# A change to a kernel

A Trainium2 kernel in raw Bass. Each change is traced through the code before it is run; then its result is given, and at the end why.

## The inputs

From the reference program:

~~~python
kernel_name = 'mk_decoder_postln_d1_seqx_r2_0a5fe8'
~~~

The reference program's inputs, by name, type and shape:

~~~text
x: float32 [16, 256, 512]
ctx_1024: float32 [16, 256, 512]
L0_attn_norm_w: float32 [512]
L0_attn_in_proj_w: float32 [2320, 512]
L0_attn_conv_w: float32 [1280, 4]
L0_attn_conv_b: float32 [1280]
L0_attn_dt_bias: float32 [16]
L0_attn_A_log: float32 [16]
L0_attn_D: float32 [16]
L0_attn_ssm_norm_w: float32 [1024]
L0_attn_out_proj_w: float32 [512, 1024]
L0_attn_post_norm_w: float32 [512]
L0_attn_gate_w: float32 [1376, 512]
L0_attn_up_w: float32 [1376, 512]
L0_attn_down_w: float32 [512, 1376]
L0_xattn_Wq: float32 [512, 512]
L0_xattn_bq: float32 [512]
L0_xattn_Wk: float32 [512, 512]
L0_xattn_bk: float32 [512]
L0_xattn_Wv: float32 [512, 512]
L0_xattn_bv: float32 [512]
L0_xattn_Wo: float32 [512, 512]
L0_xattn_bo: float32 [512]
L0_ffn_w1: float32 [2048, 512]
L0_ffn_b1: float32 [2048]
L0_ffn_w2: float32 [512, 2048]
L0_ffn_b2: float32 [512]
~~~

## The kernel

This version passes the check below. Parts that the changes do not touch are left out, as marked.

~~~python
import concourse.bass as bass
from concourse import mybir
from contextlib import ExitStack
F32 = mybir.dt.float32
F32R = mybir.dt.float32r
F16 = mybir.dt.float16
F8 = mybir.dt.float8e4
ALU = mybir.AluOpType
ACT = mybir.ActivationFunctionType
AX = mybir.AxisListType
P = 128
BATCH, SEQ, DM = 16, 256, 512
TOK = BATCH * SEQ
NT = 512
NP = TOK // NT
TT = NT // P
KD = DM // P
DI, NST, HD = 1024, 128, 64
NH = DI // HD
KI = DI // P
# ... lines 21 to 27 left out
AH, AD = 16, 32
# ... lines 29 to 31 left out
def at(eng, sem, value):
    if isinstance(value, int) and value <= 0:
        return
    eng.wait_ge(sem, value)
def wait_count(eng, sem, value, count, step):
    if isinstance(value, int):
        eng.wait_ge(sem, value)
    else:
        eng.wait_ge(sem, count)
        eng.reg_add(count, count, step)
def step_0(i):
    return isinstance(i, int) and i == 0
# ... lines 44 to 50 left out
def mm3(nc, out, l_hi, l_lo, r_hi, r_lo, first, last):
    nc.tensor.matmul(out, l_hi, r_hi, start=first, stop=False)
# ... lines 53 to 61 stand in the diff
        self.loads = [0] * self.SLOTS
    def stage(self, smalls, dves):
        self.smalls += 16 * smalls
        self.dves += dves
        return self.smalls, self.dves - dves
ROOM = 16384
SHARED = 25344
SEG = [ROOM + SHARED + o for o in (0, 41472, 74240, 107008, 115200, 123392, 156160, 172544)]
END = 229344
class Place:
    def __init__(self, nc, prefix):
        self.nc, self.prefix, self.offset = nc, prefix, None
    def start(self, offset):
        self.offset = offset
# ... lines 76 to 83 left out
class Shared:
    def __init__(self, nc, sem):
        sb = Place(nc, "sh")
        sb.start(ROOM)
        self.xf = sb("xf", [P, TT, DM])
        self.u_hi, self.u_lo = sb("u_hi", [P, KD, NT], F32R), sb("u_lo", [P, KD, NT], F32R)
        self.ident = sb("ident", [P, P])
        self.rms_eps, self.ln_eps, self.mhalf = sb("rms_eps", [P, TT]), sb("ln_eps", [P, TT]), sb("mhalf", [P, TT])
        self.post_w = sb("post_w", [P, KD])
        assert sb.offset <= ROOM + SHARED
        sb.start(SEG[7] + 13312)
        self.junk = sb("junk", [P, DM], mybir.dt.bfloat16)
        self.ms, self.rs0, self.rs = sb("ms", [P, TT]), sb("rs0", [P, TT]), sb("rs", [P, TT])
        self.rest = sb.offset
        self.s = {k: sem(f"sh_{k}") for k in "xf sq r0 r un T uhi ulo".split()}
class Stage:
# ... lines 100 to 148 stand in the diff
            else:
# ... lines 150 to 155 stand in the diff
AT_COLS = (("bq", HG), ("bk", HG), ("bv", DM), ("bo", DM), ("qscale", 1))
QM_COLS = (("b1", KF), ("b2", DM))
# ... lines 158 to 167 left out
def stage_mixer(nc, sem, su, sh, ps, x, h1, inp):
    me = Stage()
    smalls, dve_0 = su.stage(smalls=4, dves=9)
    sb = Place(nc, "mx")
    sb.start(SEG[0])
    wx_hi, wx_lo = sb("wx_hi", [P, KD, DIP - DI], F32R), sb("wx_lo", [P, KD, DIP - DI], F32R)
    sb.start(SEG[1])
    wz_hi, wz_lo = sb("wz_hi", [P, KD, DI], F32R), sb("wz_lo", [P, KD, DI], F32R)
    sb.start(SEG[2])
# ... lines 177 to 184 left out
    xc = sb("xc", [P, KI, NT])
# ... lines 186 to 188 left out
    xr = sb("xr", [P, TT, DM])
# ... lines 190 to 204 left out
    assert sb.offset <= SEG[7] + 13312
# ... lines 206 to 210 left out
    xf, u_hi, u_lo, ident, eps, mhalf, junk, ms, rs0, rs = (
        sh.xf, sh.u_hi, sh.u_lo, sh.ident, sh.rms_eps, sh.mhalf, sh.junk, sh.ms, sh.rs0, sh.rs)
    Y, BC, MISC = ps[4], ps[5:7], ps[7]
    CB = [ps[5], ps[6]] + [ps[n % 4] for n in range(2, NCONV)]
# ... lines 215 to 220 left out
    pieces = []
    for o, e in ((E_B, DIP), (E_X, E_X + 512), (E_X + 512, E_B), (E_Z, 512), (512, E_X)):
        hi, lo, at_e = win(o, e)
        for k in range(KD):
            pieces.append((wi[k][:, o:e], hi[:, k, at_e], lo[:, k, at_e], norm_w[:, k:k + 1]))
# ... lines 226 to 234 stand in the diff
    def ahead(i):
        return isinstance(i, int) and i == NP - 1
# ... lines 237 to 239 left out
    def sync(sp):
        xs, hs = tokens(x), tokens(h1)
        def main(i):
# ... lines 243 to 249 stand in the diff
                sp.wait_ge(s["sl"], NCONV * NP)
                sp.wait_ge(s["G"], NP)
                me.nxt.wt.load(sp, 4)
                sp.wait_ge(s["g"], KI * i + 4)
# ... lines 254 to 260 stand in the diff
        sp.dma_start(sh.post_w[:, :], inp["gm_cols"]).then_inc(su.small, 16)
        wt.load(sp, len(pieces))
        steps(sp, main)
# ... lines 264 to 270 stand in the diff
        def norm(i, t):
            act.wait_ge(s["r"], i + 1)
            A(xf[:, t, :], xf[:, t, :], ACT.Copy, scale=rs[:, t:t + 1]).then_inc(s["un"], 1)
        def split(i, k):
            if k == 0:
                at(act, s["zp"], KI * i)
            act.wait_ge(s["T"], KD * i + k + 1)
            A(u_hi[:, k, :], turned(i, k)[:, :], ACT.Copy).then_inc(s["uhi"], 1)
# ... lines 279 to 285 stand in the diff
            A(a_neg[:, :, :], a_log, ACT.Exp).then_inc(su.act, 1)
# ... lines 287 to 293 stand in the diff
            at(act, s["sl"], NCONV * i + max(n - 1, 0))
            A(cv[n % 2][:, :], CB[n][:, :], ACT.Identity, scale=conv_w[:, c, 3:4],
              bias=conv_b[:, c:c + 1]).then_inc(s["tap"], 1)
        def silu(i, n):
            c = CH[n]
            act.wait_ge(s["cv"], 3 * NCONV * i + 3 * (n + 1))
            if n == 0:
                at(act, s["G"], i)
# ... lines 302 to 308 stand in the diff
            act.wait_ge(s["zp"], KI * i + c + 1)
            at(act, s["gs"], 2 * KI * i + 2 * c - 2)
            at(act, s["glo"], KI * i + c - 1)
            A(zs[c % 2][:, :], MISC[:, :], ACT.Silu).then_inc(s["z"], 1)
        def main(i):
            d = {k: v[:, :, :] for k, v in dts.items()}
# ... lines 315 to 320 stand in the diff
            act.wait_ge(s["u"], i + 1)
            A(d["ln"], d["u"], ACT.Ln).then_inc(s["ln"], 1)
            tap(i, 1)
            act.wait_ge(s["dta"], i + 1)
            A(d["da"], d["dta"], ACT.Exp).then_inc(s["da"], 1)
            silu(i, 0)
            for n in range(2, NCONV - 1):
                if n == NCONV - 2:
                    act.wait_ge(s["G"], i + 1)
                    at(act, s["M"], 2 * NH * i)
                    A(g0[:, :], BC[0][:, :], ACT.Copy).then_inc(s["Ge"], 1)
                    A(g1[:, :], BC[1][:, 0:NT // 2], ACT.Copy).then_inc(s["Ge"], 1)
# ... lines 333 to 339 stand in the diff
            zsilu(i, 0)
            tap(i, NCONV - 1)
            silu(i, NCONV - 1)
            for j in range(KI):
# ... lines 344 to 351 left out
                if j == 0:
                    at(act, s["ss"], i)
# ... lines 354 to 358 left out
                if final(i) and j >= 1:
                    me.nxt.wt.high(act, j if j <= 4 else 4 + 2 * max(j - 5, 0))
# ... lines 361 to 364 left out
    def gpsimd(pool):
        G = nc.gpsimd.tensor_tensor
        def first(i):
            at(pool, s["un"], TT * i)
            pool.wait_ge(s["sq"], TT * i + TT)
            G(rs0[:, :], ms[:, :], eps[:, :], ALU.add).then_inc(s["r0"], 1)
            pool.wait_ge(s["r0"], i + 1)
            G(rs[:, :], rs0[:, :], mhalf[:, :], ALU.pow).then_inc(s["r"], 1)
        def add_squares(i, j):
            pool.wait_ge(s["gs"], 2 * KI * i + 2 * j + 2)
# ... lines 375 to 380 stand in the diff
                pool.wait_ge(s["sc"], NH * i + h + 1)
                G(m0[h % 4][:, :], m0[h % 4][:, :], g0[:, :], ALU.mult).then_inc(s["M"], 1)
                G(m1[h % 4][:, :], m1[h % 4][:, :], g1[:, :], ALU.mult).then_inc(s["M"], 1)
# ... lines 384 to 388 left out
            G(rg[:, :], v0[:, :], mhalf[:, :], ALU.pow).then_inc(s["rg"], 1)
# ... lines 390 to 392 left out
    def vector(dve):
        V = nc.vector
        def split(i, k):
            dve.wait_ge(s["uhi"], KD * i + k + 1)
            V.tensor_tensor(u_lo[:, k, :], turned(i, k)[:, :], u_hi[:, k, :].bitcast(F32), ALU.subtract).then_inc(s["ulo"], 1)
        def first(i):
# ... lines 399 to 404 left out
            dve.wait_ge(su.small, smalls)
# ... lines 406 to 417 stand in the diff
            src = CB[n][:, :].rearrange("p (b t) -> p b t", b=2)
            dst = cv[n % 2][:, :].rearrange("p (b t) -> p b t", b=2)
            for back in range(1, DCONV):
                if back > 1:
                    dve.wait_ge(s["cv"], 3 * NCONV * i + 3 * n + back - 1)
                V.scalar_tensor_tensor(dst[:, :, back:SEQ], src[:, :, 0:SEQ - back], conv_w[:, c, 3 - back:4 - back],
                                       dst[:, :, back:SEQ], ALU.mult, ALU.add).then_inc(s["cv"], 1)
        def scan(i, h):
            dve.wait_ge(s["bc"], NH * i + h + 1)
            at(dve, s["y"], KI * i + h // 2 - 1)
            bank = BC[h % 2]
            V.tensor_tensor_scan(m0[h % 4][:, :], bank[:, :], eye0[:, :], 0.0, ALU.mult, ALU.add)
            V.tensor_tensor_scan(m1[h % 4][:, 0:P], bank[:, P:SEQ], ident[:, :], 0.0, ALU.mult, ALU.add)
            V.tensor_tensor_scan(m1[h % 4][:, P:2 * P], bank[:, SEQ + P:2 * SEQ], ident[:, :], 0.0, ALU.mult,
                                 ALU.add).then_inc(s["sc"], 1)
        def scale_x(i, c):
            at(dve, s["y"], KI * i + c - 1)
            dve.wait_ge(s["xt"], KI * i + c + 1)
            V.tensor_tensor(xdt[c % 2][:, :, :].rearrange("p t (h e) -> p t h e", e=HD),
                            MISC[:, :].rearrange("p (t h e) -> p t h e", t=TT, e=HD),
                            dts["dt"][:, :, 2 * c:2 * c + 2].unsqueeze(3).to_broadcast([P, TT, 2, HD]),
                            ALU.mult).then_inc(s["xd"], 1)
        def g_low(i, j):
            dve.wait_ge(s["gs"], 2 * KI * i + 2 * j + 1)
            at(dve, s["out"], KI * i + j - 1)
            V.tensor_tensor(g_lo[j % 2][:, :], zs[j % 2][:, :], g_hi[j % 2][:, :].bitcast(F32),
                            ALU.subtract).then_inc(s["glo"], 1)
        def main(i):
            d = {k: v[:, :, :] for k, v in dts.items()}
            dve.wait_ge(s["dtt"], i + 1)
# ... lines 448 to 450 left out
            V.scalar_tensor_tensor(d["nab"], d["a"], -1.0, d["a"], ALU.mult, ALU.min).then_inc(s["nab"], 1)
            dve.wait_ge(s["ee"], i + 1)
            V.tensor_scalar(d["u"], d["ee"], 1.0, None, ALU.add).then_inc(s["u"], 1)
            dve.wait_ge(s["u"], i + 1)
            V.scalar_tensor_tensor(d["c"], d["u"], -1.0, d["ee"], ALU.add, ALU.subtract).then_inc(s["c"], 1)
            V.reciprocal(d["rec"], d["u"]).then_inc(s["rec"], 1)
            conv(i, 0)
            dve.wait_ge(s["c"], i + 1)
            dve.wait_ge(s["rec"], i + 1)
            V.tensor_tensor(d["c2"], d["c"], d["rec"], ALU.mult).then_inc(s["c2"], 1)
            dve.wait_ge(s["c2"], i + 1)
            dve.wait_ge(s["ln"], i + 1)
            V.tensor_tensor(d["sp"], d["ln"], d["c2"], ALU.subtract).then_inc(s["sp"], 1)
# ... lines 464 to 468 left out
            V.tensor_tensor(d["dta"], d["dt"], a_neg[:, :, :], ALU.mult).then_inc(s["dta"], 1)
            conv(i, 1)
            dve.wait_ge(s["da"], i + 1)
            V.tensor_copy(da_hl[:, :, 0:NH], d["da"]).then_inc(s["dah"], 1)
# ... lines 473 to 480 stand in the diff
            dve.wait_ge(s["dac"], 3 * i + 1)
            for b in range(2):
                V.memset(daT[0:2 * NH, SEQ * b:SEQ * b + 1].bitcast(F32), 0.0).then_inc(s["dac"], 1)
# ... lines 484 to 496 stand in the diff
                if j >= 1:
# ... lines 498 to 504 left out
                V.scalar_tensor_tensor(xc[:, j, :], xc[:, j, :], d_col[:, j:j + 1], Y[:, :], ALU.mult,
# ... lines 506 to 510 left out
                V.tensor_tensor(zs[j % 2][:, :], xc[:, j, :], zs[j % 2][:, :], ALU.mult).then_inc(s["g"], 1)
                if final(i) and 2 <= j <= 5:
                    me.nxt.wt.low(dve, j - 1)
# ... lines 514 to 516 left out
            if final(i):
                me.nxt.wt.low(dve, 8)
            dve.wait_ge(s["ss"], i + 1)
            V.tensor_scalar(v0[:, :], Y[:, 0:TT], 1.0 / DI, RMS_EPS, ALU.mult, ALU.add).then_inc(s["sse"], 1)
            dve.wait_ge(s["out"], KI * i + KI)
            dve.wait_ge(s["xr"], 16 * i + 16)
# ... lines 523 to 528 left out
    def tensor(pe):
        T = nc.tensor
        def turn(i, k):
            if k == 0:
                if step_0(i):
                    pe.wait_ge(su.small, smalls)
                pe.wait_ge(s["un"], TT * i + TT)
                at(pe, s["sc"], NH * i)
            elif k >= 2 and not step_0(i):
                pe.wait_ge(s["ulo"], KD * i + k - 1)
            for t in range(TT):
                last = T.transpose(turned(i, k)[:, P * t:P * t + P], xf[:, t, P * k:P * k + P], ident[:, :])
# ... lines 541 to 544 left out
        def project(bank, e, also=None):
            w_hi, w_lo, cut = win(e, e + P)
            for k in range(KD):
                if also is not None and k == KD - 1:
                    pe.wait_ge(*also)
                last = mm3(nc, bank[:, :], w_hi[:, k, cut], w_lo[:, k, cut],
                           u_hi[:, k, :], u_lo[:, k, :], k == 0, k == KD - 1)
# ... lines 552 to 558 stand in the diff
                at(pe, s["h1"], TT * i)
# ... lines 560 to 566 stand in the diff
                pe.wait_ge(s["xd"], KI * i + c)
            project(MISC, E_Z + P * c).then_inc(s["zp"], 1)
        def turn_x(i, c):
            pe.wait_ge(s["z"], KI * i + c + 1)
            pe.wait_ge(s["sl"], NCONV * i + 3 + c)
            for t in range(TT):
                last = T.transpose(MISC[:, P * t:P * t + P], xc[:, c, P * t:P * t + P], ident[:, :])
            last.then_inc(s["xt"], 1)
        def spread(i, h):
# ... lines 576 to 580 left out
            elif h >= 2:
                pe.wait_ge(s["sc"], NH * i + h - 1)
            T.matmul(BC[h % 2][:, :], sel[:, h:h + 1].to_broadcast([P, P]), daT[:, :], start=True, stop=True).then_inc(s["bc"], 1)
# ... lines 584 to 595 left out
            last.then_inc(s["y"], 1)
        def chunk_out(i, j):
# ... lines 598 to 604 stand in the diff
                           wout_hi[:, j, :], wout_lo[:, j, :], j == 0, j == KI - 1)
# ... lines 606 to 612 stand in the diff
            for k in range(KD):
                last = mm3(nc, MISC[0:NH, :], w_hi[:, k, cut], w_lo[:, k, cut],
                           u_hi[:, k, :], u_lo[:, k, :], k == 0, k == KD - 1)
            last.then_inc(s["dtp"], 1)
            conv_in(i, 0, (s["dtc"], i + 1))
            for t in range(TT):
                last = T.transpose(MISC[:, NH * t:NH * t + NH], sq[0:NH, P * t:P * t + P], ident[0:NH, 0:NH])
            last.then_inc(s["dtt"], 1)
# ... lines 621 to 623 left out
            pe.wait_ge(s["dal"], i + 1)
            for t in range(TT):
                last = T.transpose(Y[0:2 * NH, P * t:P * t + P], da_hl[:, t, :].bitcast(F32), ident[:, :])
            last.then_inc(s["dat"], 1)
# ... lines 628 to 635 left out
            last.then_inc(s["G"], 1)
# ... lines 637 to 666 left out
            last.then_inc(s["ss"], 1)
# ... lines 668 to 671 left out
def residual_norm(nc, dve, s, i, r, stats, mv, rstd, out):
# ... lines 673 to 680 left out
    for t in range(TT):
        nc.vector.tensor_scalar(out[:, t, :], r[:, t, :], mv[:, t, 0:1], rstd[:, t:t + 1], ALU.subtract,
                                ALU.mult).then_inc(s["ln"], 1)
# ... lines 684 to 689 left out
def stage_gated_mlp(nc, sem, su, sh, ps, prev, x, h1, x1, inp):
    me = Stage()
    smalls, dve_0 = su.stage(smalls=0, dves=0)
    sb = Place(nc, "gm")
# ... lines 694 to 716 left out
    xr = sb("xr", [P, TT, DM])
# ... lines 718 to 726 left out
    hf, u_hi, u_lo, ident, post_w, rms_eps, ln_eps, mhalf, junk, ms, rs0, rs = (
# ... lines 728 to 732 left out
    pieces, gu_done, dn_done = [], [], []
# ... lines 734 to 743 left out
    me.wt = wt = Weights(nc, su, [r[:, t, :] for t in range(TT)] + [xr[:, t, :] for t in range(TT)], pieces,
                         lambda n: n % (2 * TT))
# ... lines 746 to 749 left out
    s = {**sh.s, **{k: sem(f"gm_{k}") for k in names}}
# ... lines 751 to 753 left out
    def sync(sp):
        xs, hs, os = tokens(x), tokens(h1), tokens(x1)
        def main(i):
            at(sp, s["hx"], TT * i)
            sp.dma_start(xr[:, :, :], xs[i]).then_inc(s["xr"], 16)
            at(sp, s["st"], 16 * i)
            sp.dma_start(r[:, :, :], hs[i]).then_inc(s["hr"], 16)
            sp.wait_ge(s["T"], KD * (i + B) + KD)
            sp.dma_start(hf[:, :, :], os[0] if final(i) else hs[i + 1]).then_inc(s["xf"], 16)
            if final(i):
                me.nxt.load_small(sp)
                sp.wait_ge(s["hx"], TT * NP)
                me.nxt.wt.load(sp, 4)
# ... lines 767 to 769 left out
                me.nxt.wt.load(sp, 8)
            sp.wait_ge(s["ln"], TT * i + TT)
# ... lines 772 to 778 stand in the diff
        def stats_norm(i):
            act.wait_ge(s["xf"], 16 * (i + B) + 16)
            for t in range(TT):
                act.wait_ge(s["sq"], TT * (i + B) + t)
                A(junk[:, :], hf[:, t, :], ACT.Square, scale=DM ** -0.5, accum_out=ms[:, t:t + 1]).then_inc(s["sq"], 1)
            act.wait_ge(s["r"], i + B + 1)
            for t in range(TT):
                A(hf[:, t, :], hf[:, t, :], ACT.Copy, scale=rs[:, t:t + 1]).then_inc(s["un"], 1)
# ... lines 787 to 796 left out
        def high(i, j):
            n = rows(j)
            act.wait_ge(s["m"], KM * i + j + 1)
            at(act, s["dn"], KM * i + j - 1)
            A(m_hi[j % 2][0:n, :], m[j % 2][0:n, :], ACT.Copy).then_inc(s["mh"], 1)
        def main(i):
# ... lines 803 to 805 left out
            for j in range(KM):
                if step_0(i):
                    if j == 0:
                        act.wait_ge(prev.s["out"], KI * NP)
                    elif j == 2:
                        act.wait_ge(prev.s["st"], 16 * NP)
# ... lines 812 to 821 left out
                elif 5 <= j <= 8:
                    act.wait_ge(s["up"], KM * i + 4)
                    act.wait_ge(su.small, me.nxt.smalls)
# ... lines 825 to 835 left out
    def gpsimd(pool):
        G = nc.gpsimd.tensor_tensor
        def first(i):
            pool.wait_ge(s["un"], TT * (i + B))
            pool.wait_ge(s["sq"], TT * (i + B) + TT)
            G(rs0[:, :], ms[:, :], rms_eps[:, :], ALU.add).then_inc(s["r0"], 1)
            pool.wait_ge(s["r0"], i + B + 1)
            G(rs[:, :], rs0[:, :], mhalf[:, :], ALU.pow).then_inc(s["r"], 1)
        def main(i):
            pool.wait_ge(s["xr"], 16 * i + 16)
            pool.wait_ge(s["hr"], 16 * i + 16)
            for t in range(TT):
                G(r[:, t, :], r[:, t, :], xr[:, t, :], ALU.add).then_inc(s["hx"], 1)
# ... lines 849 to 855 left out
    def vector(dve):
        V = nc.vector
        def split(i, k):
            dve.wait_ge(s["uhi"], KD * (i + B) + k + 1)
            V.tensor_tensor(u_lo[:, k, :], turned(k)[:, :], u_hi[:, k, :].bitcast(F32), ALU.subtract).then_inc(s["ulo"], 1)
        def product(i, j):
# ... lines 862 to 866 left out
            V.tensor_tensor(m[j % 2][0:n, :], GU[(2 * j + 1) % 3][0:n, :], sg[j % 2][0:n, :], ALU.mult).then_inc(s["m"], 1)
        def low(i, j):
            n = rows(j)
            dve.wait_ge(s["mh"], KM * i + j + 1)
            V.tensor_tensor(m_lo[j % 2][0:n, :], m[j % 2][0:n, :], m_hi[j % 2][0:n, :].bitcast(F32),
                            ALU.subtract).then_inc(s["ml"], 1)
        def main(i):
            if step_0(i):
                wt.low(dve, split_by(0))
            for j in range(KM):
                product(i, j)
                if step_0(i):
                    if j == 2:
                        dve.wait_ge(prev.s["st"], 16 * NP)
# ... lines 881 to 900 left out
    def tensor(pe):
        T = nc.tensor
        def turn(i, k):
            if k == 0:
                if isinstance(i, int) and i == NP:
                    pe.wait_ge(s["xf"], 16 * (i + B) + 16)
                else:
                    pe.wait_ge(s["un"], TT * (i + B) + TT)
            elif k == 1:
# ... lines 910 to 915 left out
        def project(bank, way, j, n):
            hi, lo, cut = gu_hi[j // 4], gu_lo[j // 4], slice(P * (j % 4), P * (j % 4) + n)
            for k in range(KD):
                ins = mm3(nc, bank[0:n, :], hi[:, k, way, cut], lo[:, k, way, cut], u_hi[:, k, :], u_lo[:, k, :],
                          k == 0, k == KD - 1)
            return ins
# ... lines 922 to 928 stand in the diff
            project(GU[2 * j % 3], 0, j, n).then_inc(s["gt"], 1)
            at(pe, s["sg"], KM * i + j)
            project(GU[(2 * j + 1) % 3], 1, j, n).then_inc(s["up"], 1)
        def down(i, j):
            n = rows(j)
            if j == 0 and step_0(i):
                pe.wait_ge(prev.s["h1"], TT * NP)
# ... lines 936 to 942 stand in the diff
                           dn_hi[j][0:n, :], dn_lo[j][0:n, :], j == 0, j == KM - 1)
# ... lines 944 to 959 left out
def stage_attention(nc, sem, su, sh, ps, prev, x1, x2, inp):
    QS, SL = 8, 16
    me = Stage()
    smalls, dve_0 = su.stage(smalls=2, dves=4)
    me.smalls = smalls
    sb = Place(nc, "at")
# ... lines 966 to 1004 left out
    xf, u_hi, u_lo, ident, eps, mhalf = sh.xf, sh.u_hi, sh.u_lo, sh.ident, sh.ln_eps, sh.mhalf
    SC, PT, O, AB = ps[0:4], ps[4], ps[5], ps[6:8]
    B = 2 * NP
    pieces = []
# ... lines 1009 to 1018 left out
    me.wt = wt = Weights(nc, su, [o[:, g, :] for g in range(HG)] + [t[:, :, :].rearrange("p t k -> p (t k)") for t in pr],
                         pieces, lambda n: n % 4 + 4 * (8 <= n < 12))
# ... lines 1021 to 1026 left out
    AHEAD = 9
# ... lines 1028 to 1032 left out
    def before(i, slot, more=True):
# ... lines 1034 to 1066 left out
        V = nc.vector
# ... lines 1068 to 1074 left out
    def sync(sp):
        xs, os = tokens(x1), tokens(x2)
# ... lines 1077 to 1099 left out
        sp.wait_ge(prev.s["st"], 16 * NP)
        steps(sp, main)
        store(NP - 1)
    def scalar(act):
# ... lines 1104 to 1107 left out
        def round_qk(i, slot):
# ... lines 1109 to 1112 left out
            act.wait_ge(s["proj"], before(i, slot) + 1)
# ... lines 1114 to 1133 left out
        def main(i):
            more = not final(i)
            for n in range(QS):
# ... lines 1137 to 1149 left out
                elif n % 2 == 0 and n > 0:
# ... lines 1151 to 1162 left out
                if not more and n >= 3:
                    act.wait_ge(s["proj"], before(i, 4) + 1)
                    me.nxt.wt.high(act, min(2 * (n - 2), 12))
        act.wait_ge(su.dve, dve_0 + 4)
        for n in range(SL - AHEAD):
# ... lines 1168 to 1174 stand in the diff
        heads_out(NP - 1, HG - 1)
        round_out(NP - 1, HG - 1)
    def gpsimd(pool):
        G = nc.gpsimd.tensor_tensor
        def normed(i):
# ... lines 1180 to 1182 left out
            for t in range(TT):
                nc.gpsimd.tensor_scalar(r[:, t, :], r[:, t, :], mv[:, t, 0:1], rstd[:, t:t + 1], ALU.subtract,
                                        ALU.mult).then_inc(s["ln"], 1)
        def out_low(i, g):
            pool.wait_ge(s["ohi"], HG * i + g + 1)
            G(o_lo[:, g, :], o[:, g, :], o_hi[:, g, :].bitcast(F32), ALU.subtract).then_inc(s["olo"], 1)
        def main(i):
# ... lines 1190 to 1202 left out
            pool.wait_ge(s["xr"], 16 * i + 16)
            for t in range(TT):
                G(r[:, t, :], r[:, t, :], bo[:, :], ALU.add).then_inc(s["hx"], 1)
        pool.wait_ge(su.small, smalls)
# ... lines 1207 to 1209 left out
    def vector(dve):
        V = nc.vector
        def split_u(i, k):
            dve.wait_ge(s["uhi"], KD * (i + B) + k + 1)
            V.tensor_tensor(u_lo[:, k, :], turned(k)[:, :], u_hi[:, k, :].bitcast(F32), ALU.subtract).then_inc(s["ulo"], 1)
        def take(i, slot):
            name, g = SLOT[slot]
            if name == "o":
                dve.wait_ge(s["proj"], before(i, slot) + 1)
                residual(i - 1, g, bank(i, slot))
            elif name == "v":
                dve.wait_ge(s["proj"], before(i, slot) + 1)
                V.tensor_tensor(v[:, g, :], bank(i, slot)[:, :], bv, ALU.add).then_inc(s["pout"], 1)
            else:
                lo, hi, bias = (q_lo, q_hi, bq) if name == "q" else (k_lo, k_hi, bk)
                dve.wait_ge(s["phi"], rounded(i, slot) + 1)
                V.scalar_tensor_tensor(lo[:, g, :], bank(i, slot)[:, :], bias[:, g:g + 1], hi[:, g, :].bitcast(F32), ALU.add,
                                       ALU.subtract).then_inc(s["pout"], 1)
        def residual(i, t, src):
            dve.wait_ge(s["hx"], TT * i + t + 1)
            V.tensor_tensor(r[:, t, :], src[:, :], r[:, t, :], ALU.add).then_inc(s["pout"], 1)
# ... lines 1231 to 1246 left out
        def invert(i, g):
            hi, lo = slice(4 * g, 4 * g + 4), slice(AH + 4 * g, AH + 4 * g + 4)
# ... lines 1249 to 1254 left out
        def normalise(i, g):
            dve.wait_ge(s["rb"], HG * i + g + 1)
            dve.wait_ge(s["ou"], HG * i + g + 1)
            V.tensor_tensor(o[:, g, :], AB[0][:, :], o[:, g, :], ALU.mult).then_inc(s["on"], 1)
# ... lines 1259 to 1299 left out
        for n, slot in enumerate(range(AHEAD, SL)):
# ... lines 1301 to 1307 left out
        for t in range(TT):
            dve.wait_ge(s["proj"], before(n, AHEAD) + t + 1)
            residual(n, t, LATE[t])
        for t in range(TT):
            statistics(n, t, before(n, AHEAD) + t + 1)
        gather(n)
    def tensor(pe):
        T = nc.tensor
        def turn(i, k):
            if k == 0:
                pe.wait_ge(s["xf"], 16 * (i + B) + 16)
            for t in range(TT):
                ins = T.transpose(turned(k)[:, P * t:P * t + P], xf[:, t, P * k:P * k + P], ident[:, :])
            ins.then_inc(s["T"], 1)
        def project(i, slot, half):
            name, g = SLOT[slot]
            out = bank(i, slot)
            early = isinstance(i, int) and i < 0
# ... lines 1326 to 1336 stand in the diff
                pe.wait_ge(s["ulo"], KD * (i + 1 + B) + 2 * half + 2)
            elif name == "k" and g == 0:
                pe.wait_ge(s["clo"], KD * (i + 1) + 2 * half + 2)
            a, e = w[f"w{name}"], slice(P * g, P * g + P)
            hi, lo = {"q": (u_hi, u_lo), "k": (c_hi, c_lo), "v": (c_hi, c_lo), "o": (o_hi, o_lo)}[name]
            for k in range(2 * half, 2 * half + 2):
                if name in ("q", "k"):
                    last = mm3(nc, out[:, :], a[0][:, k, e], a[1][:, k, e], hi[:, k, :], lo[:, k, :], k == 0, k == KD - 1)
                else:
                    last = mm3(nc, out[:, :], hi[:, k, e], lo[:, k, e], a[0][:, k, :], a[1][:, k, :], k == 0, k == KD - 1)
            if half == 1:
                last.then_inc(s["proj"], 1)
        def scores(i, n):
            g, b = n // 2, n % 2
            if n == 0:
                pe.wait_ge(s["pout"], before(i - 1, 12) + 1)
            elif n == 2:
                pe.wait_ge(s["pout"], before(i - 1, 13) + 1)
            elif n == 4:
                pe.wait_ge(s["pout"], before(i - 1, 14) + 1)
            elif n == 6:
                pe.wait_ge(s["pout"], before(i, 4) + 1)
# ... lines 1359 to 1372 left out
        def values(i, n):
# ... lines 1374 to 1377 left out
            if g == 0:
                pe.wait_ge(s["pout"], before(i, 2 * b + 1) + 1)
# ... lines 1380 to 1393 left out
        def main(i):
            more = not final(i)
            for n in range(QS):
# ... lines 1397 to 1400 left out
                if n == 0 and not step_0(i):
                    pe.wait_ge(s["pout"], before(i, 0))
                    turn_r(i - 1, HG - 1)
                elif n % 2 == 0 and n > 0:
                    pe.wait_ge(s["pout"], before(i, 2 * n, more))
# ... lines 1406 to 1451 left out
        for slot in range(AHEAD, SL):
# ... lines 1453 to 1478 left out
def stage_quantised_mlp(nc, sem, su, sh, ps, prev, x2, out, inp):
    me = Stage()
    smalls, dve_0 = su.stage(smalls=1, dves=2)
    sb = Place(nc, "qm")
# ... lines 1483 to 1495 left out
    slots = [sb(f"stage{n}", [P, DM]) for n in range(8)]
# ... lines 1497 to 1507 left out
    xf, u_hi, u_lo, ident, eps, mhalf = sh.xf, sh.u_hi, sh.u_lo, sh.ident, sh.ln_eps, sh.mhalf
    pieces = [(inp["w1T"].rearrange("(k p) e -> p k e", p=P)[:, :, P * c:P * c + P], w1_hi[c][:, :, :],
               w1_lo[c][:, :, :], None) for c in range(KF)]
    pieces += [(inp["w2T"][P * c:P * c + P, :], w2q[:, c, :], None, None) for c in range(KF)]
    me.wt = wt = Weights(nc, su, [t[:, :] for t in slots], pieces, lambda n: n % 8)
# ... lines 1513 to 1524 left out
    def sync(sp):
        xs, os = tokens(x2), tokens(out)
        def main(i):
            at(sp, s["st"], 16 * i)
            sp.dma_start(r[:, :, :], xs[i]).then_inc(s["xr"], 16)
            if not final(i):
                sp.wait_ge(s["T"], KD * (i + B) + KD)
                sp.dma_start(xf[:, :, :], xs[i + 1]).then_inc(s["xf"], 16)
            sp.wait_ge(s["ln"], TT * i + TT)
            sp.dma_start(os[i], r[:, :, :]).then_inc(s["st"], 16)
        wt.load(sp, len(pieces))
        sp.wait_ge(prev.s["st"], 16 * NP)
        steps(sp, main)
        sp.wait_ge(s["st"], 16 * NP)
    def scalar(act):
# ... lines 1540 to 1557 left out
        act.wait_ge(su.small, smalls)
# ... lines 1559 to 1561 left out
    def vector(dve):
        V = nc.vector
        def split(i, k):
            dve.wait_ge(s["uhi"], KD * (i + B) + k + 1)
            V.tensor_tensor(u_lo[:, k, :], MISC[:, :], u_hi[:, k, :].bitcast(F32), ALU.subtract).then_inc(s["ulo"], 1)
        def main(i):
            dve.wait_ge(s["xr"], 16 * i + 16)
# ... lines 1569 to 1577 left out
        wt.low(dve, len(pieces))
        dve.wait_ge(su.dve, dve_0 + 2)
        steps(dve, main)
    def tensor(pe):
# ... lines 1582 to 1584 left out
        def turn(i, k):
            if k == 0:
                pe.wait_ge(s["xf"], 16 * (i + B) + 16)
            else:
                pe.wait_ge(s["ulo"], KD * (i + B) + k)
            for t in range(TT):
                ins = T.transpose(MISC[:, P * t:P * t + P], xf[:, t, P * k:P * k + P], ident[:, :])
            ins.then_inc(s["T"], 1)
        def main(i):
# ... lines 1594 to 1600 stand in the diff
                               u_hi[:, k, :], u_lo[:, k, :], k == 0, k == KD - 1)
                last.then_inc(s["h"], 1)
            if not final(i):
# ... lines 1604 to 1610 stand in the diff
                for c in range(KF):
                    last = T.matmul(YB[t][:, :], h8[:, c, P * t:P * t + P], w2q[:, c, :], start=(c == 0),
# ... lines 1613 to 1627 left out
def build(nc, inp, out):
    with ExitStack() as ctx:
        def sem(name):
            return ctx.enter_context(nc.semaphore(name))
        su, sh = Counts(sem), Shared(nc, sem)
        ps = [ctx.enter_context(nc.psum_tensor(f"ps{b}", [P, 512], F32)) for b in range(8)]
        h1 = nc.dram_tensor("h1_scratch", (TOK, DM), F32, kind="Internal").ap()
        x1 = nc.dram_tensor("x1_scratch", (TOK, DM), F32, kind="Internal").ap()
        x2 = nc.dram_tensor("x2_scratch", (TOK, DM), F32, kind="Internal").ap()
        mx = stage_mixer(nc, sem, su, sh, ps, inp["x"], h1, inp)
        gm = stage_gated_mlp(nc, sem, su, sh, ps, mx, inp["x"], h1, x1, inp)
        at = stage_attention(nc, sem, su, sh, ps, gm, x1, x2, inp)
        qm = stage_quantised_mlp(nc, sem, su, sh, ps, at, x2, out, inp)
# ... lines 1641 to 1663 left out
def kernel(**inputs):
# ... lines 1665 to 1673 left out
    small = {
# ... lines 1675 to 1708 left out
~~~

## The check

Each version is built for the chip and then run in the instruction-level simulator with its race detector on. The run must end, and the outputs must be finite and agree with the reference within bounds. A version can fail by a data race, a semaphore race, a deadlock, NaN or inf, wrong values, a read of memory that it has not written, or a refusal by the build. The simulator fills memory that was never written with NaN and refuses most reads of bytes that still belong to an earlier tile.

## Change 1, to the kernel above

~~~diff
--- before.py
+++ after.py
@@ -53,9 +53,11 @@
     nc.tensor.matmul(out, l_hi, r_lo, start=False, stop=False)
     return nc.tensor.matmul(out, l_lo, r_hi, start=False, stop=last)
 class Counts:
-    SLOTS = 12
+    SLOTS = 24
     def __init__(self, sem):
         self.small, self.hi, self.lo = sem("set_small"), sem("set_hi"), sem("set_lo")
+        self.pool_scaled, self.pool_hi, self.pool_lo = sem("set_pool_scaled"), sem("set_pool_hi"), sem("set_pool_lo")
+        self.pool_pieces = 0
         self.load = [sem(f"set_load{r}") for r in range(self.SLOTS)]
         self.act, self.dve = sem("set_act"), sem("set_dve")
         self.smalls = self.his = self.los = self.dves = 0
@@ -100,49 +102,59 @@
     def __init__(self):
         self.nxt = None
 class Weights:
-    def __init__(self, nc, su, slots, pieces, slot_of):
+    def __init__(self, nc, su, slots, pieces, slot_of, pool_from=None):
         self.nc, self.su, self.pieces = nc, su, []
         self.load_next = self.act_next = self.dve_next = 0
+        self.pool_next = pool_from
         last = {}
         for n, (src, hi, lo, scale) in enumerate(pieces):
             slot = slot_of(n)
             su.loads[slot] += 16
-            su.his += 1
-            su.los += lo is not None
+            p = dict(src=src, hi=hi, lo=lo, scale=scale, slot=slot, loaded=su.loads[slot], before=last.get(slot))
+            p["by_pool"] = pool_from is not None and n >= pool_from
+            if p["by_pool"]:
+                su.pool_pieces += 1
+                p["scaled"], p["hi_at"], p["lo_at"] = su.pool_pieces, (su.pool_hi, su.pool_pieces), (su.pool_lo, su.pool_pieces)
+            else:
+                su.his += 1
+                su.los += lo is not None
+                p["hi_at"], p["lo_at"] = (su.hi, su.his), (su.lo, su.los)
             cols = 1
             for d in hi.shape[1:]:
                 cols *= d
             staged = slots[slot][0:hi.shape[0], 0:cols]
             if len(hi.shape) == 3:
                 staged = staged.rearrange("p (k e) -> p k e", k=hi.shape[1])
-            self.pieces.append(dict(src=src, hi=hi, lo=lo, scale=scale, slot=slot, loaded=su.loads[slot],
-                                    his=su.his, los=su.los, staged=staged, before=last.get(slot)))
+            p["staged"] = staged
+            self.pieces.append(p)
             last[slot] = n
     def lows(self, n=-1):
-        return self.pieces[n]["los"]
+        return self.pieces[n]["lo_at"]
     def highs(self, n=-1):
-        return self.pieces[n]["his"]
+        return self.pieces[n]["hi_at"]
     def load(self, sp, upto):
         for p in self.pieces[self.load_next:upto]:
             if p["before"] is not None:
                 before = self.pieces[p["before"]]
                 if before["lo"] is None:
-                    sp.wait_ge(self.su.hi, before["his"])
+                    sp.wait_ge(*before["hi_at"])
                 else:
-                    sp.wait_ge(self.su.lo, before["los"])
+                    sp.wait_ge(*before["lo_at"])
             sp.dma_start(p["staged"], p["src"]).then_inc(self.su.load[p["slot"]], 16)
         self.load_next = max(self.load_next, upto)
     def high(self, act, upto):
         for p in self.pieces[self.act_next:upto]:
+            if p["by_pool"]:
+                continue
             act.wait_ge(self.su.load[p["slot"]], p["loaded"])
             kind = {"saturate": False} if p["lo"] is None else {} if p["scale"] is None else {"scale": p["scale"]}
             self.nc.scalar.activation(p["hi"], p["staged"], ACT.Copy, **kind).then_inc(self.su.hi, 1)
         self.act_next = max(self.act_next, upto)
     def low(self, dve, upto):
         for p in self.pieces[self.dve_next:upto]:
-            if p["lo"] is None:
+            if p["lo"] is None or p["by_pool"]:
                 continue
-            dve.wait_ge(self.su.hi, p["his"])
+            dve.wait_ge(*p["hi_at"])
             hi = p["hi"].bitcast(F32)
             if p["scale"] is None:
                 ins = self.nc.vector.tensor_tensor(p["lo"], p["staged"], hi, ALU.subtract)
@@ -150,6 +162,16 @@
                 ins = self.nc.vector.scalar_tensor_tensor(p["lo"], p["staged"], p["scale"], hi, ALU.mult, ALU.subtract)
             ins.then_inc(self.su.lo, 1)
         self.dve_next = max(self.dve_next, upto)
+    def by_pool(self, pool, upto):
+        G = self.nc.gpsimd
+        for p in self.pieces[self.pool_next:upto]:
+            pool.wait_ge(self.su.load[p["slot"]], p["loaded"])
+            G.tensor_scalar(p["staged"], p["staged"], p["scale"], None, ALU.mult).then_inc(self.su.pool_scaled, 1)
+            pool.wait_ge(self.su.pool_scaled, p["scaled"])
+            G.tensor_copy(p["hi"], p["staged"]).then_inc(self.su.pool_hi, 1)
+            pool.wait_ge(*p["hi_at"])
+            G.tensor_tensor(p["lo"], p["staged"], p["hi"].bitcast(F32), ALU.subtract).then_inc(self.su.pool_lo, 1)
+        self.pool_next = max(self.pool_next, upto)
 MX_COLS = (("eye0", NT), ("norm_w", KD), ("ssm_w", KI), ("conv_w", NCONV * DCONV), ("conv_b", NCONV),
            ("d_col", KI), ("dt_bias", TT * NH), ("a_log", TT * NH))
 GM_COLS = (("post_w", KD),)
@@ -226,9 +248,12 @@
     IN_PIECES = len(pieces)
     for k in range(KI):
         pieces.append((wo[k], wout_hi[:, k, :], wout_lo[:, k, :], ssm_w[:, k:k + 1]))
-    wt = Weights(nc, su, [xc[:, c, :] for c in range(KI)] + [xr[:, t, :] for t in range(TT)], pieces,
-                 lambda n: n % KI if n < IN_PIECES else KI + n % TT)
-    names = ("xr st dtp dtc dtt in G dat bc zp xt y out ss a nab ee u ln c rec c2 sp dt dta da dah dal "
+    sb.start(SEG[6])
+    places = [xc[:, c, :] for c in range(KI)] + [sb(f"stage{n}", [P, NT])[:, :] for n in range(KI)]
+    sb.start(SEG[3])
+    places += [sb(f"stage{KI + n}", [P, NT])[:, :] for n in range(KD)] + [xr[:, t, :] for t in range(TT)]
+    wt = Weights(nc, su, places, pieces, lambda n: n if n < IN_PIECES else IN_PIECES + n % TT, IN_PIECES)
+    names = ("x0 xr st dtp dtc dtt in G dat bc zp xt y out ss a nab ee u ln c rec c2 sp dt dta da dah dal "
              "dac tap cv sl Ge z xd sc M t g gs glo acc sse rg h1").split()
     s = {**sh.s, **{k: sem(f"mx_{k}") for k in names}}
     me.s = s
@@ -243,7 +268,7 @@
             sp.wait_ge(s["T"], KD * i + KD)
             sp.dma_start(xf[:, :, :], hs[0] if final(i) else xs[i + 1]).then_inc(s["xf"], 16)
             if step_0(i):
-                sp.wait_ge(su.lo, wt.lows())
+                sp.wait_ge(*wt.lows())
             at(sp, s["st"], 16 * i)
             sp.dma_start(xr[:, :, :], xs[i]).then_inc(s["xr"], 16)
             if final(i):
@@ -254,7 +279,8 @@
                 me.nxt.wt.load(sp, 12)
             sp.wait_ge(s["h1"], TT * i + TT)
             sp.dma_start(hs[i], xr[:, :, :]).then_inc(s["st"], 16)
-        sp.dma_start(xf[:, :, :], xs[0]).then_inc(s["xf"], 16)
+        sp.dma_start(xf[:, 0:2, :], xs[0][:, 0:2, :]).then_inc(s["x0"], 16)
+        sp.dma_start(xf[:, 2:4, :], xs[0][:, 2:4, :]).then_inc(s["xf"], 16)
         sp.dma_start(cols[:, :], inp["mx_cols"]).then_inc(su.small, 16)
         sp.dma_start(ident[:, :], inp["ident"]).then_inc(su.small, 16)
         sp.dma_start(sel_f[:, :], inp["sel"]).then_inc(su.small, 16)
@@ -264,7 +290,9 @@
     def scalar(act):
         A = nc.scalar.activation
         def square(i, t):
-            if t == 0:
+            if t == 0 and step_0(i):
+                act.wait_ge(s["x0"], 16)
+            elif t == (2 if step_0(i) else 0):
                 act.wait_ge(s["xf"], 16 * i + 16)
             at(act, s["sq"], TT * i + t)
             A(junk[:, :], xf[:, t, :], ACT.Square, scale=DM ** -0.5, accum_out=ms[:, t:t + 1]).then_inc(s["sq"], 1)
@@ -279,7 +307,7 @@
         def first(i):
             for t in range(TT):
                 square(i, t)
-            for t in range(TT):
+            for t in range(2):
                 norm(i, t)
             act.wait_ge(su.small, smalls)
             act.wait_ge(su.dve, dve_0 + 7)
@@ -287,7 +315,7 @@
             wt.high(act, KD)
             for k in range(KD):
                 split(i, k)
-            wt.high(act, IN_PIECES)
+            wt.high(act, 2 * KD)
         def tap(i, n):
             c = CH[n]
             act.wait_ge(s["in"], NCONV * i + n + 1)
@@ -302,7 +330,7 @@
             if n == 2:
                 at(act, s["g"], KI * i)
                 if step_0(i):
-                    act.wait_ge(su.lo, wt.lows(IN_PIECES - 1))
+                    act.wait_ge(*wt.lows(2 * KD - 1))
             dst = bT[:, :] if c == 8 else cT[:, :] if c == 9 else xc[:, c, :]
             A(dst, cv[n % 2][:, :], ACT.Silu).then_inc(s["sl"], 1)
         def zsilu(i, c):
@@ -315,6 +343,8 @@
             act.wait_ge(s["dtp"], i + 1)
             at(act, s["acc"], 7 * i)
             A(sq[0:NH, :], MISC[0:NH, :], ACT.Copy).then_inc(s["dtc"], 1)
+            if step_0(i):
+                wt.high(act, 3 * KD - 1)
             tap(i, 0)
             act.wait_ge(s["nab"], i + 1)
             A(d["ee"], d["nab"], ACT.Exp).then_inc(s["ee"], 1)
@@ -333,7 +363,7 @@
                 tap(i, n)
                 silu(i, n - 1)
                 if step_0(i):
-                    wt.high(act, IN_PIECES + (n - 1 if n < 5 else KI))
+                    wt.high(act, min(3 * KD + 2 * (n - 1), IN_PIECES))
                 if n >= 5:
                     square(i + 1, n - 5)
             silu(i, NCONV - 2)
@@ -375,6 +405,9 @@
             at(pool, s["acc"], 7 * i + j - 1)
             G(acc[:, :], acc[:, :], sq[:, :], ALU.add).then_inc(s["acc"], 1)
         def main(i):
+            if step_0(i):
+                pool.wait_ge(su.small, smalls)
+                wt.by_pool(pool, len(pieces))
             first(i + 1)
             pool.wait_ge(s["Ge"], 2 * i + 2)
             for h in range(NH):
@@ -406,12 +439,15 @@
             V.tensor_scalar(a_log, a_log, 85.0, None, ALU.min).then_inc(su.dve, 1)
             dve.wait_ge(su.dve, dve_0 + 6)
             V.tensor_copy(sel[0:2 * NH, :], sel_f[:, :]).then_inc(su.dve, 1)
+            dve.wait_ge(s["r"], i + 1)
+            for t in range(2, TT):
+                V.tensor_scalar(xf[:, t, :], xf[:, t, :], rs[:, t:t + 1], None, ALU.mult).then_inc(s["un"], 1)
             wt.low(dve, KD)
             for k in range(KD):
                 split(i, k)
             dve.wait_ge(su.act, 1)
             V.tensor_scalar(a_neg[:, :, :], a_neg[:, :, :], -1.0, None, ALU.mult).then_inc(su.dve, 1)
-            wt.low(dve, IN_PIECES)
+            wt.low(dve, 3 * KD)
         def conv(i, n):
             c = CH[n]
             dve.wait_ge(s["tap"], NCONV * i + n + 1)
@@ -473,8 +509,10 @@
             dve.wait_ge(s["dah"], i + 1)
             V.tensor_tensor(da_hl[:, :, NH:2 * NH], d["da"], da_hl[:, :, 0:NH].bitcast(F32),
                             ALU.subtract).then_inc(s["dal"], 1)
-            conv(i, 2)
-            conv(i, 3)
+            for n in range(2, 4):
+                conv(i, n)
+                if step_0(i):
+                    wt.low(dve, 3 * KD + n - 1)
             dve.wait_ge(s["dat"], i + 1)
             at(dve, s["bc"], NH * i)
             V.tensor_copy(daT[0:2 * NH, :], Y[0:2 * NH, :]).then_inc(s["dac"], 1)
@@ -484,13 +522,13 @@
             for n in range(4, NCONV - 1):
                 conv(i, n)
                 if step_0(i):
-                    wt.low(dve, IN_PIECES + n - 1)
+                    wt.low(dve, 3 * KD + n - 1)
             scan(i, 0)
             scan(i, 1)
             scale_x(i, 0)
             conv(i, NCONV - 1)
             if step_0(i):
-                wt.low(dve, IN_PIECES + KI)
+                wt.low(dve, IN_PIECES)
             for j in range(KI):
                 if j + 1 < KI:
                     scan(i, 2 * j + 2)
@@ -552,7 +590,7 @@
             return last
         def conv_in(i, n, also=None):
             if step_0(i) and n % 4 == 2:
-                pe.wait_ge(su.lo, wt.lows(n // 4 * KD + 2 * KD - 1))
+                pe.wait_ge(*wt.lows(n // 4 * KD + 2 * KD - 1))
             if n >= 4:
                 pe.wait_ge(s["cv"], 3 * NCONV * i + 3 * (n - 3))
             elif n == 2:
@@ -560,7 +598,7 @@
             project(CB[n], E_X + P * CH[n], also).then_inc(s["in"], 1)
         def z_in(i, c):
             if step_0(i) and c % 4 == 0:
-                pe.wait_ge(su.lo, wt.lows(c // 4 * KD + 4 * KD - 1))
+                pe.wait_ge(*wt.lows(c // 4 * KD + 4 * KD - 1))
             if c == 0:
                 pe.wait_ge(s["a"], i + 1)
             else:
@@ -598,7 +636,7 @@
             if j == 0:
                 pe.wait_ge(s["cv"], 3 * NCONV * (i + 1))
                 if step_0(i):
-                    pe.wait_ge(su.lo, wt.lows())
+                    pe.wait_ge(*wt.lows())
             pe.wait_ge(s["glo"], KI * i + j + 1)
             for t in range(TT):
                 last = mm3(nc, ps[t][:, :], g_hi[j % 2][:, P * t:P * t + P], g_lo[j % 2][:, P * t:P * t + P],
@@ -606,7 +644,7 @@
             last.then_inc(s["out"], 1)
         def main(i):
             if step_0(i):
-                pe.wait_ge(su.lo, wt.lows(KD - 1))
+                pe.wait_ge(*wt.lows(KD - 1))
             pe.wait_ge(s["ulo"], KD * i + KD)
             at(pe, s["xd"], KI * i)
             w_hi, w_lo, cut = win(E_DT, DIP)
@@ -772,7 +810,7 @@
             sp.dma_start(os[i], r[:, :, :]).then_inc(s["st"], 16)
         wt.load(sp, len(pieces))
         sp.wait_ge(prev.s["st"], 16 * NP)
-        sp.wait_ge(su.lo, wt.lows())
+        sp.wait_ge(*wt.lows())
         steps(sp, main)
     def scalar(act):
         A = nc.scalar.activation
@@ -922,7 +960,7 @@
         def gate_up(i, j):
             n = rows(j)
             if step_0(i) and j % 4 == 0:
-                pe.wait_ge(su.lo, wt.lows(gu_done[j // 4]))
+                pe.wait_ge(*wt.lows(gu_done[j // 4]))
             if step_0(i) and j == 1:
                 pe.wait_ge(prev.s["sse"], NP)
             at(pe, s["m"], KM * i + max(j - 1, 0))
@@ -936,7 +974,7 @@
             elif j == 0:
                 pe.wait_ge(s["res"], TT * i)
             if step_0(i):
-                pe.wait_ge(su.lo, wt.lows(dn_done[j]))
+                pe.wait_ge(*wt.lows(dn_done[j]))
             pe.wait_ge(s["ml"], KM * i + j + 1)
             for t in range(TT):
                 last = mm3(nc, ps[t][:, :], m_hi[j % 2][0:n, P * t:P * t + P], m_lo[j % 2][0:n, P * t:P * t + P],
@@ -1168,7 +1206,7 @@
             wt.high(act, 8 if n < 3 else 2 * n + 2)
             round_qk(-1, AHEAD + n)
         wt.high(act, len(pieces))
-        act.wait_ge(su.lo, wt.lows())
+        act.wait_ge(*wt.lows())
         act.wait_ge(prev.s["st"], 16 * NP)
         steps(act, main)
         take_rT(NP - 1, HG - 1)
@@ -1326,11 +1364,11 @@
             if half == 0:
                 if early:
                     at(pe, s["pout"], before(i, slot) - 3)
-                    pe.wait_ge(su.lo, wt.lows(slot - AHEAD))
+                    pe.wait_ge(*wt.lows(slot - AHEAD))
                 else:
                     pe.wait_ge(s["pout"], before(i, slot) - 1)
                     if step_0(i) and slot in (0, 4):
-                        pe.wait_ge(su.lo, wt.lows(10 if slot == 0 else 15))
+                        pe.wait_ge(*wt.lows(10 if slot == 0 else 15))
                 if name == "o" and g == 0:
                     pe.wait_ge(s["olo"], HG * i)
             if name == "q" and g == 0:
@@ -1594,7 +1632,7 @@
             pe.wait_ge(s["ulo"], KD * (i + B) + KD)
             for c in range(KF):
                 if step_0(i):
-                    pe.wait_ge(su.lo, wt.lows(c))
+                    pe.wait_ge(*wt.lows(c))
                 at(pe, s["h8"], KF * i + max(c - 2, 0))
                 for k in range(KD):
                     last = mm3(nc, HB[c % 3][:, :], w1_hi[c][:, k, :], w1_lo[c][:, k, :],
@@ -1604,7 +1642,7 @@
                 turn(i + 1, 0)
             at(pe, s["y16"], TT * i)
             if step_0(i):
-                pe.wait_ge(su.hi, wt.highs())
+                pe.wait_ge(*wt.highs())
                 pe.wait_ge(prev.s["bn"], TT * NP)
             wait_count(pe, s["h8"], KF * i + KF, h8_count, KF)
             for t in range(TT):
~~~

### Trace

1. The hunks in order.
- `Counts`: SLOTS 12 to 24; adds `pool_scaled`, `pool_hi`, `pool_lo`.
- `Weights`: pieces from `pool_from` on count on the pool semaphores; `lows`/`highs` return (semaphore, value) pairs; `high` and `low` skip pool pieces; new `by_pool`.
- Mixer staging: 20 places for the input pieces (xc, SEG[6], SEG[3]) plus 4 in xr.
- sync: waits take pairs; the first xf load is split over `x0` and `xf`.
- scalar: square waits on `x0`; `first` norms t=0,1 only; high limits become 2*KD, 3*KD-1, then min(3*KD+2(n-1), 20); silu's wait becomes lows(7).
- gpsimd: `by_pool` for the wout pieces in main(0).
- vector: norms t=2,3; low limits become 3*KD, 3*KD+n-1, IN_PIECES.
- tensor and later stages: waits rewritten with pairs.

2. Piece and slot numbers. KD = 512/128 = 4, KI = 8, and five windows of four give IN_PIECES = 20. The eight wout pieces are 20..27. Places number 8+8+4+4 = 24, so slots run 0..23 and `load` has 24 entries. Piece n < 20 uses slot n; wout pieces use 20 + n%4, that is 20..23 twice. Indexing holds.

3. Space. SEG[6] = 41728+156160 = 197888; eight stages of 2048 bytes end at 214272 = SEG[7]. SEG[3] = 148736; four end at 156928 = SEG[4]. The mixer buffers sharing those bytes are in left-out lines, so no aliasing finding can be drawn either way.

4. Split load of xf. Can square(0,0) read bytes not loaded? t=0 waits `x0` ≥ 16, which covers xf rows 0,1; t=2 waits `xf` ≥ 16, covering 2,3. Each DMA has its own semaphore, and the Trainium skill's DMA page says only the full 16 means all data has landed. Both waits are for the full count. Closed.

5. Norms on two engines. Can the DVE scale xf[2] before its square on ACT? DVE waits `r` ≥ 1; pool produces `r` after `sq` ≥ 4, so all four squares have completed. ACT contributes un 1,2 and DVE two more. PE's turn(0,0) waits `un` ≥ 4, a total that needs all four. Closed; `rs` also comes through `r`.

6. Pool path. Operands are F32 staging in SBUF and a [P,1] scale, and no PSUM is involved, so GpSimd can access them. The chain is: load wait, scale in place, wait `pool_scaled`, copy to hi, wait `pool_hi` through `hi_at`, subtract, `pool_lo`. The values are 1..8. `ssm_w` is covered by `pool.wait_ge(su.small, smalls)` = 64, met by four DMAs. sync reloads slot 20 for piece 24 after `pool_lo` ≥ 1. The xr load in main(0) waits `wt.lows()` = (`pool_lo`, 8). Does SP block pool? The loads of pieces 20..23 precede the first such wait, and pool's preceding `first` work needs only the earlier x loads. Closed.

7. xc reuse. silu(0,2) is the first write of xc in the order that sends the two non-xc channels to bT and cT. It waits lows(2*KD-1) = (`su.lo`, 8), and xc stages exactly pieces 0..7. Closed, provided that CH has the order suggested by turn_x's `NCONV*i + 3 + c` wait.

8. ACT highs against DVE lows at the start. `high(upto)` handles pieces below upto, each adding 1 to `su.hi`. For the mixer, piece n has `hi_at` = (`su.hi`, n+1) for n < 20. ACT `first(0)`: `wt.high(act, KD)` makes 4, the splits follow, and `wt.high(act, 2 * KD)` makes 8. ACT main(0): waits `dtp`, copies sq, then `wt.high(act, 3 * KD - 1)` = high(11), pieces 8..10, so `su.hi` = 11. Next it issues tap(0,0) and then `act.wait_ge(s["nab"], i + 1)`.

9. DVE `first(0)`: norms 2,3, `wt.low(dve, KD)`, the four splits, a_neg, then `wt.low(dve, 3 * KD)` = low(12). That includes piece 11, whose wait is `dve.wait_ge(*p["hi_at"])` = `su.hi` ≥ 12. ACT has supplied 11 by the point in step 8.

10. Question: does ACT supply the twelfth before it depends on DVE's main? After high(11), ACT's next call of `high` is in the loop at n = 2, with min(12+2, 20) = 14. Before it stand the waits on `nab`, `u`, `dta`, and silu(0,0)'s `cv` ≥ 3. All are incremented by DVE main(0) instructions. The printed ACT lines from `dtp` through the loop are contiguous in the hunk and the listing, and tap's body contains no high.

11. Could DVE `first` come after main(0), so that the wait is harmless? The splits producing `ulo` are in the same function, before low(12). PE main(0) waits `ulo` ≥ KD, then makes `dtp`. `dtc` follows on ACT, `dtt` on PE, and DVE main(0) begins with `dve.wait_ge(s["dtt"], i + 1)`. So `first` must precede main on DVE, and its last call, low(12), is issued before the `nab` instruction. Waits on one queue hold everything behind them.

12. Could another increment bring `su.hi` to 12? Pool pieces use `pool_hi`. The next stages' `high` calls are reached on the same ACT queue only later. No printed increment helps. In the old code ACT issued `wt.high(act, IN_PIECES)` in `first`, which made 20 and met every low in DVE's `first`. The new limits leave 11 against 12.

13. Remaining DVE lows, briefly: low(13), low(14), then 15..19 and 20 against ACT's 14, 16, 18, 20. These lie beyond the block. PE's waits on lows(7), lows(11) and later ones need `su.lo` counts that DVE could reach only after the blocked point; conv_in(0,6) needs 12.

14. Forecast. Staging aliases cannot be judged from the printed lines, while the cycle is met on every schedule: DVE waits for `su.hi` = 12, and ACT sits at 11 waiting for `nab` from DVE. The weight loads and pool work can proceed, but neither changes that count. The run is expected to stop in the mixer's first pass.

Verdict before the run: it deadlocks (chance of passing: 3 in 100).

### Result

The version deadlocked.

~~~text
DeadlockException: Deadlock detected!
simulate(): machine quiescent with 59 timeline(s) still parked — deadlock:
  core 0 I-2783: parked on SemWait { wait: SyncWait { sync_type: semaphore, id: 133, ant_name: Some("sh_sq"), wait_mode: sem_ge_imm, wait_value: Some(8), wait_reg: None }, receive_overhead_ns: 35 }
  core 0 I-301: parked on SemWait { wait: SyncWait { sync_type: semaphore, id: 185, ant_name: Some("mx_h1"), wait_mode: sem_ge_imm, wait_value: Some(4), wait_reg: None }, receive_overhead_ns: 0 }
  core 0 I-3358: parked on SemWait { wait: SyncWait { sync_type: semaphore, id: 101, ant_name: Some("set_hi"), wait_mode: sem_ge_imm, wait_value: Some(12), wait_reg: None }, receive_overhead_ns: 7 }
[cut]
~~~

## Trying a fix

Steps 8 to 10 found this: the parked wait on `set_hi` for 12 is the vector queue's `wt.low(dve, 3 * KD)`, while `wt.high(act, 3 * KD - 1)` leaves 11. Piece 11 must be rounded before ACT's `nab` wait. The message is cut; `sh_sq` 8 and `mx_h1` 4 follow from this stop.

~~~diff
--- before.py
+++ after.py
@@ -345,5 +345,5 @@
             A(sq[0:NH, :], MISC[0:NH, :], ACT.Copy).then_inc(s["dtc"], 1)
             if step_0(i):
-                wt.high(act, 3 * KD - 1)
+                wt.high(act, 3 * KD)
             tap(i, 0)
             act.wait_ge(s["nab"], i + 1)
~~~

ACT now brings `su.hi` to 12 before `tap(i, 0)`, so `low(12)` finishes and DVE reaches `nab`. Later highs of 14, 16, 18 and 20 stay ahead of lows 13, 14, 15 and 16 onward, and each follows only work that DVE does earlier. No space or count total changes. The remaining risk is that the staging at `SEG[6]` and `SEG[3]` shares bytes with mixer buffers on left-out lines; those are likely first written after the lows. Chance of passing: 90 in 100.

The patched version passed the check.

The pass confirms that the twelfth `su.hi` increment, issued before ACT's `nab` wait, removes the cycle; the patched version was not run on a chip. The patch cures the fault and adds no wait. It rounds one piece before `tap(0, 0)` instead of after it and keeps the Pool path, the staging and the split load. The forecast's "likely first written after the lows" guessed at left-out lines.

## Why change 1 failed

An in-order queue must issue an increment before it waits on work that stands behind the consumer of that increment. The rule follows from the code's own queues and waits. Before the change, `wt.high(act, IN_PIECES)` in ACT's `first` issued every input piece ahead of the waits of `main`. A chip would be expected to hang too: the Trainium skill's page "Debugging Trainium Hangs" lists an unsatisfiable set of semaphore waits as a cause.

The trace in hindsight. The forecast of a deadlock was right, and steps 8 to 11 decided it.

Step 13 is false in "PE's waits on lows(7), lows(11) and later ones need `su.lo` counts that DVE could reach only after the blocked point". `lows(7)` asks for `su.lo` ≥ 8, and the Vector engine finishes pieces 0 to 10 before it parks, giving 11. `lows(11)`, which asks for 12, and the later ones on `su.lo` are out of reach.

Step 3 left aliasing open and step 7 leaned on the unprinted `CH` order. The patched version keeps both layouts and the Pool path, and the check found no fault in them.

To carry over. When split work is moved from one early call into smaller limits on two in-order queues, compare each consumer limit with the producer limit issued before the producer's next wait on work that stands behind that consumer limit. Here 12 stood against 11.
